# Prologue rework: weight quantisation shared with ScalarE, LayerNorms of the first two chunks reordered around the first down-projection, first softplus inputs moved to the decay banks, first up-projections issued early

A Trainium2 kernel in raw Bass, reviewed for correctness before it was run.

## The reference

~~~python
import numpy as np
import jax
import jax.numpy as jnp
def _softmax(x, axis=-1):
    return jax.nn.softmax(x, axis=axis)
def _gelu(x):
    return jax.nn.gelu(x, approximate=True)
def _silu(x):
    return jax.nn.silu(x)
def _sigmoid(x):
    return jax.nn.sigmoid(x)
def _layernorm(x, axis=-1, eps=1e-05):
    m = jnp.mean(x, axis=axis, keepdims=True)
    v = jnp.var(x, axis=axis, keepdims=True)
    return (x - m) / jnp.sqrt(v + eps)
def _scatter_add(tgt, idx, src, axis=0):
    return tgt.at[idx].add(src)
def _segment_sum(src, seg, n):
    return jax.ops.segment_sum(src, seg, n)
kernel_name = 'mk_macaron_d1_jaxref_r4_6ff480'
def setup_inputs(seed: int=0):
    np.random.seed(seed)
    _w = jnp.asarray
    def _L0_attn_setup():
        import jax, jax.numpy as jnp
        import numpy as np
        B, L, D_INNER, D_STATE, DT_RANK = (4, 256, 512, 16, 128)
        key = jax.random.key(seed)
        ks = jax.random.split(key, 4)
        x = jax.random.normal(ks[0], (B, L, D_INNER), dtype=jnp.float32)
        W_x = jax.random.normal(ks[1], (DT_RANK + 2 * D_STATE, D_INNER), dtype=jnp.float32) * 0.02
        W_dt = jax.random.uniform(ks[2], (D_INNER, DT_RANK), dtype=jnp.float32, minval=-0.1, maxval=0.1)
        b_dt = jax.random.normal(ks[3], (D_INNER,), dtype=jnp.float32) * 0.02
        A_log = jnp.log(jnp.tile(jnp.arange(1, D_STATE + 1, dtype=jnp.float32)[None, :], (D_INNER, 1)))
        D_param = jnp.ones((D_INNER,), dtype=jnp.float32)
        return {'x': x, 'W_x': W_x, 'W_dt': W_dt, 'b_dt': b_dt, 'A_log': A_log, 'D_param': D_param}
    _L0_attn_in = _L0_attn_setup()
    def _L0_ffn_setup():
        import jax, jax.numpy as jnp
        import numpy as np
        EPS = 1e-08
        def _quantize(w):
            gamma = jnp.mean(jnp.abs(w))
            return jnp.clip(jnp.round(w / (gamma + EPS)), -1.0, 1.0)
        def _bitlinear(x, w):
            return jnp.matmul(x, _quantize(w).T)
        key = jax.random.key(seed)
        k1, k2, k3, k4 = jax.random.split(key, 4)
        d, h = (512, 1408)
        x = jax.random.normal(k1, (4, 512, d), dtype=jnp.float32)
        w1 = jax.random.normal(k2, (h, d), dtype=jnp.float32)
        w2 = jax.random.normal(k3, (h, d), dtype=jnp.float32)
        w3 = jax.random.normal(k4, (d, h), dtype=jnp.float32)
        return {'x': x, 'w1': w1, 'w2': w2, 'w3': w3}
    _L0_ffn_in = _L0_ffn_setup()
    _d = {'L0_attn_x': _L0_attn_in['x'], 'L0_attn_W_x': _L0_attn_in['W_x'], 'L0_attn_W_dt': _L0_attn_in['W_dt'], 'L0_attn_b_dt': _L0_attn_in['b_dt'], 'L0_attn_A_log': _L0_attn_in['A_log'], 'L0_attn_D_param': _L0_attn_in['D_param'], 'L0_ffn_w1': _L0_ffn_in['w1'], 'L0_ffn_w2': _L0_ffn_in['w2'], 'L0_ffn_w3': _L0_ffn_in['w3']}
    _x0 = _d['L0_attn_x']
    _d['L0_attn_x'] = jax.random.normal(jax.random.fold_in(jax.random.key(seed), 1), (1, 2048, 512), dtype=_x0.dtype)
    del _x0
    return _d
def reference(L0_attn_x, L0_attn_W_x, L0_attn_W_dt, L0_attn_b_dt, L0_attn_A_log, L0_attn_D_param, L0_ffn_w1, L0_ffn_w2, L0_ffn_w3):
    def _L0_attn_ref(x, W_x, W_dt, b_dt, A_log, D_param):
        import jax, jax.numpy as jnp
        import numpy as np
        B, L, D_INNER, D_STATE, DT_RANK = (4, 256, 512, 16, 128)
        Bn, Ln, Din = x.shape
        xz = jnp.einsum('bld,kd->blk', x, W_x)
        dt_raw = xz[..., :DT_RANK]
        b_ssm = xz[..., DT_RANK:DT_RANK + D_STATE]
        c_ssm = xz[..., DT_RANK + D_STATE:]
        dt = jax.nn.softplus(jnp.einsum('blr,dr->bld', dt_raw, W_dt) + b_dt)
        a = -jnp.exp(A_log)
        d_a = jnp.exp(dt[..., None] * a[None, None])
        dbx = dt[..., None] * b_ssm[:, :, None, :] * x[..., None]
        def step(h, inp):
            da_t, dbx_t, c_t = inp
            h = da_t * h + dbx_t
            y = jnp.einsum('bdn,bn->bd', h, c_t)
            return (h, y)
        h0 = jnp.zeros((Bn, Din, D_STATE), dtype=x.dtype)
        _, ys = jax.lax.scan(step, h0, (jnp.swapaxes(d_a, 0, 1), jnp.swapaxes(dbx, 0, 1), jnp.swapaxes(c_ssm, 0, 1)))
        y = jnp.swapaxes(ys, 0, 1)
        return y + x * D_param
    def _L0_ffn_ref(x, w1, w2, w3):
        import jax, jax.numpy as jnp
        import numpy as np
        EPS = 1e-08
        def _quantize(w):
            gamma = jnp.mean(jnp.abs(w))
            return jnp.clip(jnp.round(w / (gamma + EPS)), -1.0, 1.0)
        def _bitlinear(x, w):
            return jnp.matmul(x, _quantize(w).T)
        x1 = _bitlinear(x, w1)
        x2 = _bitlinear(x, w2)
        hidden = jax.nn.sigmoid(x1) * x2
        return _bitlinear(hidden, w3)
    x = L0_attn_x
    x = x + 0.5 * _L0_ffn_ref(_layernorm(x, axis=-1), L0_ffn_w1, L0_ffn_w2, L0_ffn_w3)
    x = x + _L0_attn_ref(_layernorm(x, axis=-1), L0_attn_W_x, L0_attn_W_dt, L0_attn_b_dt, L0_attn_A_log, L0_attn_D_param)
    x = x + 0.5 * _L0_ffn_ref(_layernorm(x, axis=-1), L0_ffn_w1, L0_ffn_w2, L0_ffn_w3)
    return x
_drawn_inputs = setup_inputs
def setup_inputs(seed=0):
    import zlib
    import numpy as np
    out = dict(_drawn_inputs(seed))
    spreads = {'L0_attn_D_param': (1.0, 0.6)}
    factors = {'L0_attn_W_x': 8.0, 'L0_attn_W_dt': 8.0, 'L0_attn_b_dt': 34.483, 'L0_attn_A_log': 8.0}
    for name, (base, spread) in spreads.items():
        noise = np.random.default_rng([zlib.crc32(name.encode()), seed]).standard_normal(out[name].shape)
        drawn = base * np.exp(spread * noise) if base else spread * noise
        out[name] = jnp.asarray(drawn.astype(out[name].dtype))
    for name, factor in factors.items():
        out[name] = (out[name] * factor).astype(out[name].dtype)
    return out
~~~

## The kernel before

This version passed the check below.

Parts that the change does not touch are left out, as marked.

~~~python
from contextlib import ExitStack
import concourse.bass as bass
from concourse import mybir
F32 = mybir.dt.float32
F16 = mybir.dt.float16
ALU = mybir.AluOpType
ACT = mybir.ActivationFunctionType
P = 128
T, D, H = 2048, 512, 1408
NS, RANK = 16, 128
KD, KH = D // P, H // P
TC = 256
DBX_RING, PROD_RING, X_RING = 3, 3, 3
ROWS = 4
HID_RING = 8
NC = T // TC
BC = 2 * NS
LN_EPS, Q_EPS = 1e-5, 1e-8
X_SCALE = 32.0
HID_SCALE = 2 * X_SCALE
AT_PE = dict(
    up1=[0, 1, 1, 1, 2, 3, 20, 22, 30, 30, 31], down1=[50, 53],
    up2=[53, 60, 70, 70, 70, 71, 72, 80, 92, 112, 123], down2=[151, 153], mean2=30, var2=33, spread2=53,
    mean1=70, var1=71, spread1=73, xz=81, z0=91, z1=93, mean0=131, var0=131, spread0=143)
AT_ACT = dict(
# ... lines 26 to 29 left out
AT_DVE = dict(
# ... lines 31 to 33 left out
AT_POOL = dict(
# ... lines 35 to 38 left out
def macaron(nc, xT, w_xT, w_dtT, b_dt, a_log, d_param, w1T, w2T, w3T, outT):
    ctx = ExitStack()
    with ctx:
        ctx.enter_context(nc.allow_non_contiguous_dma(reason="small per-channel parameters"))
        def sb(name, shape, dt=F32):
            return ctx.enter_context(nc.sbuf_tensor(name, shape, dt))
        def pb(name, shape):
            return ctx.enter_context(nc.psum_tensor(name, shape, F32))
        def sem(name):
            return ctx.enter_context(nc.semaphore(name))
# ... lines 49 to 91 left out
        x_lo = sb("x_lo", [P, 2, KD, TC], F16)
        tanh = sb("tanh", [P, 3, TC])
        hid = sb("hid", [P, HID_RING, TC])
        hid_hi = sb("hid_hi", [P, KH, TC], F16)
        hid_lo = sb("hid_lo", [P, KH, TC], F16)
        dt_raw = sb("dt_raw", [P, TC])
        bc_out = sb("bc_out", [BC, TC])
        bc_dram = nc.dram_tensor("bc_dram", (2, BC, TC), F32, kind="Internal").ap()
        sp_e = sb("sp_e", [P, KD, TC])
        sp_t = sb("sp_t", [P, KD, TC])
        decay = [pb(f"decay{i}", [P, 2, TC]) for i in range(2)]
        states = pb("states", [P, KD, TC])
        work = [pb(f"work{i}", [P, 2, TC]) for i in range(3)]
        stat = pb("stat", [P, 2, TC])
        gamma_bank = decay[0]
        ln0_bank, z1_bank, bc_bank = work[1], work[0], work[2]
        w_loaded = [[sem(f"w{m}_{q}_loaded") for q in range(KD)] for m in range(3)]
        params_loaded = sem("params_loaded")
        x_loaded = [sem("x_even_loaded"), sem("x_odd_loaded")]
        x2_stored = [sem(f"x2_{i}_stored") for i in range(X_RING)]
        consts_ready = sem("consts_ready")
        ident_zeroed, ident_ready = sem("ident_zeroed"), sem("ident_ready")
        abs_summed_act, abs_summed_dve = sem("abs_summed_act"), sem("abs_summed_dve")
        gamma_summed, thr_step = sem("gamma_summed"), sem("thr_step")
        below_ready, quantised = sem("below_ready"), sem("quantised")
        below_pool = sem("below_ready_pool")
        a_exp, a_ready = sem("a_exp"), sem("a_ready")
        ln_mean = [sem(f"ln{i}_mean") for i in range(3)]
        ln_centred = [sem(f"ln{i}_centred") for i in range(3)]
        ln_square = [sem(f"ln{i}_square") for i in range(3)]
        ln_var = [sem(f"ln{i}_var") for i in range(3)]
        ln_std = [sem(f"ln{i}_std") for i in range(3)]
        ln_rstd = [sem(f"ln{i}_rstd") for i in range(3)]
        ln_spread = [sem(f"ln{i}_spread") for i in range(3)]
        ln_out = [sem(f"ln{i}_out") for i in range(3)]
        ln_hi = [sem("ffn1_in_hi"), None, sem("ffn2_in_hi")]
        ln_lo = [sem("ffn1_in_lo"), None, sem("ffn2_in_lo")]
        fold_x = [sem(f"ln{i}_fold_x") for i in range(3)]
        fold_sq = [sem(f"ln{i}_fold_sq") for i in range(3)]
        up_done, tanh_done, hid_done = sem("up_done"), sem("tanh_done"), sem("hid_done")
        hi_done, lo_done = sem("hid_hi_done"), sem("hid_lo_done")
# ... lines 133 to 154 left out
        EVENS, ODDS = NS // 2, NS // 2 - 1
# ... lines 156 to 160 left out
            return (NS - 1) * c + (n if n == 0 else n - 1)
        def prod_user(use):
            c, i = divmod(use, NS - 1)
            return c, (i if i == 0 else i + 1)
        def wait_x1_added(engine, c):
            if first(c):
                engine.wait_ge(first_x1_added, 1)
            else:
                engine.wait_ge(x1_added, 16 * c)
        def which_before(f, which):
            return which if isinstance(f, int) and f in (1, 2 * NC - 1) else 1 - which
        def hid_slot(which, h):
            return (h + which * HID_RING // 2) % HID_RING
        W1_CUT = 5
        W_CUTS = [0, 2, 5, 8, KH]
        W_DVE = [(0, 1), (0, 3)]
        DVE_QUARTERS = [sum(w <= m for w, _ in W_DVE) for m in range(3)]
        ACT_QUARTERS = [KD * (m + 1) - DVE_QUARTERS[m] for m in range(3)]
        def first(c):
            return isinstance(c, int) and c == 0
        def last(c):
            return isinstance(c, int) and c == NC - 1
        def before_last(c):
            return isinstance(c, int) and c == NC - 2
        def scan_all(engine, scan_chunk):
            for c in range(NC):
                scan_chunk(c, c % 2)
        def bcast(row):
            return row.unsqueeze(1).to_broadcast([P, KD, TC])
        def softplus_tail(waits, engine, c, par):
            waits.wait_ge(sp_w, c + 1)
            engine.tensor_tensor(sp_t[:, :, :], sp_e[:, :, :], sp_t[:, :, :], ALU.subtract).then_inc(sp_tail, 1)
            waits.wait_ge(sp_tail, 3 * c + 1)
            waits.wait_ge(sp_ln, c + 1)
            engine.tensor_tensor(sp_t[:, :, :], sp_l, sp_t[:, :, :], ALU.add).then_inc(sp_tail, 1)
            waits.wait_ge(sp_tail, 3 * c + 2)
            engine.tensor_tensor(dt[:, par, :, :], dt[:, par, :, :], sp_t[:, :, :], ALU.add).then_inc(sp_tail, 1)
            waits.wait_ge(sp_tail, 3 * c + 3)
            engine.tensor_tensor(u[:, par, :, :], dt[:, par, :, :], xln[:, :, :], ALU.mult).then_inc(u_done, 1)
        def fold(waits, engine, summed, count, dst, src):
            engine.tensor_tensor(dst[:, 0:2, :], src[:, 0:2, :], src[:, 2:4, :], ALU.add).then_inc(summed, 1)
            waits.wait_ge(summed, 2 * count - 1)
            engine.tensor_tensor(dst[:, 0, :], dst[:, 0, :], dst[:, 1, :], ALU.add).then_inc(summed, 1)
        def weights(m, lo, hi):
            if m < 2:
                return ((q1, q2)[m][:, :, lo * P:hi * P],
# ... lines 207 to 210 left out
        def _(sp):
# ... lines 212 to 215 left out
            def load_x(par, tok):
                nc.sync.dma_start(x_in[:, par, :, :], x_v[:, :, tok]).then_inc(x_loaded[par], 16)
            def load_w(m):
                n_tiles = KD if m < 2 else KH
# ... lines 220 to 229 left out
            load_w(2)
            nc.sync.dma_start(wx[:, :, :], wx_v[:, :, 0:RANK]).then_inc(params_loaded, 16)
            nc.sync.dma_start(wbc[:, :, :], wx_v[:, :, RANK:RANK + BC]).then_inc(params_loaded, 16)
            nc.sync.dma_start(wdt[:, :], w_dtT).then_inc(params_loaded, 16)
            nc.sync.dma_start(a_neg[:, :, :], a_log.rearrange("(k p) n -> p k n", p=P)).then_inc(params_loaded, 16)
            nc.sync.dma_start(bdt[:, :], b_dt.rearrange("(k p) -> p k", p=P)).then_inc(params_loaded, 16)
            nc.sync.dma_start(dpar[:, :], d_param.rearrange("(k p) -> p k", p=P)).then_inc(params_loaded, 16)
            def tokens(c):
                return slice(c * TC, (c + 1) * TC) if isinstance(c, int) else bass.ds(c * TC, TC)
# ... lines 239 to 285 left out
        def _(pe):
# ... lines 287 to 310 left out
            def ffn_up(f, which, h):
# ... lines 312 to 327 left out
                ins.then_inc(up_done, 1)
            def ffn_down(f, which, pair):
                bank = bank_of(which, KH + pair)
                pe.wait_ge(hid_done, KH * f + KH - 2 + pair)
# ... lines 332 to 345 left out
            def project_dt_raw(c):
                pe.wait_ge(ln_out[1], c + 1)
                for k in range(KD):
                    ins = mm(stat[:, 0, :], wx[:, k, :], xln[:, k, :], k == 0, k == KD - 1)
                ins.then_inc(dt_raw_mm, 1)
            def project_bc(c, bank):
                for k in range(KD):
                    ins = mm(bank[0:BC, 1, :], wbc[:, k, :], xln[:, k, :], k == 0, k == KD - 1)
                ins.then_inc(bc_mm, 1)
            def project_dt(c, pair, bank):
                pe.wait_ge(dt_raw_done, c + 1)
                if not first(c):
                    pe.wait_ge(bc_read, c + 1)
                    if pair == 1:
                        pe.wait_ge(z_read, KD * c + 2)
                for j in range(2):
                    m = 2 * pair + j
                    ins = mm(bank[:, j, :], wdt[:, m * P:(m + 1) * P], dt_raw[:, :], True, True)
                ins.then_inc(z_done, 1)
            def gamma_of(m):
                pe.wait_ge(abs_summed_act, ACT_QUARTERS[m])
                pe.wait_ge(abs_summed_dve, DVE_QUARTERS[m])
                if m:
                    pe.wait_ge(thr_step, 3 * m - 2)
                for q in range(KD):
                    ins = mm(gamma_bank[:, 0, m:m + 1], ones[:, :], part_sum[:, m, q:q + 1], q == 0, q == KD - 1)
                ins.then_inc(gamma_summed, 1)
            pe.wait_ge(consts_ready, 3)
            pe.wait_ge(x_loaded[0], 16)
            ln_mean_of(0, 1, x_in[:, 0, :, :])
            ln_var_of(0, 1)
            gamma_of(0)
            pe.wait_ge(ident_ready, 1)
            ln_spread_of(0, 1)
            gamma_of(1)
            pe.wait_ge(ln_hi[0], 1)
            pe.wait_ge(ln_lo[0], 1)
            for h in range(KH):
                if h in W_CUTS:
                    pe.wait_ge(quantised, 3 + W_CUTS.index(h))
                if h == 2:
                    gamma_of(2)
                ffn_up(0, 0, h)
            pe.wait_ge(quantised, 10)
            for pair in range(2):
                ffn_down(0, 0, pair)
            pe.wait_ge(hid_done, KH)
            ln_mean_of(0, 2, None, ln0_bank)
            pe.wait_ge(ln_out[0], 1)
            ln_mean_of(1, 1, None)
            ln_var_of(1, 1, True)
            ln_spread_of(1, 1)
            pe.wait_ge(params_loaded, 16 * 6)
            project_dt_raw(0)
            ln_var_of(0, 2, True, ln0_bank)
            project_dt(0, 0, stat)
            project_dt(0, 1, z1_bank)
            ln_spread_of(0, 2, ln0_bank)
            project_bc(0, bc_bank)
            pe.wait_ge(z_read, KD)
            def beside_scan(c, now):
                if not first(c):
                    if now == AT_PE["mean2"]:
                        if last(c):
                            pe.wait_ge(z_read, KD * NC)
                        else:
                            pe.wait_ge(ln_out[0], c + 2)
                        ln_mean_of(2, c, None)
                    if now == AT_PE["var2"]:
                        ln_var_of(2, c, True)
                    if now == AT_PE["spread2"]:
                        ln_spread_of(2, c)
                if not last(c):
                    if now == AT_PE["mean1"]:
                        pe.wait_ge(down_read, 2 * ffn1_pass(c + 1) + 2)
                        if first(c):
                            pe.wait_ge(z_read, KD)
                        else:
                            pe.wait_ge(ln_out[2], c)
# ... lines 425 to 431 left out
                        project_bc(c + 1, stat)
                    if now == AT_PE["z0"]:
                        project_dt(c + 1, 0, stat)
                    if now == AT_PE["z1"]:
                        project_dt(c + 1, 1, stat)
                if not last(c) and not before_last(c):
                    if now == AT_PE["mean0"]:
                        pe.wait_ge(z_read, KD * (c + 2))
                        ln_mean_of(0, c + 3, None)
                    if now == AT_PE["var0"]:
                        ln_var_of(0, c + 3)
                    if now == AT_PE["spread0"]:
                        ln_spread_of(0, c + 3)
                if not last(c):
                    for h in due(AT_PE["up1"], now):
                        if h == 0:
                            pe.wait_ge(ln_hi[0], c + 2)
                            pe.wait_ge(ln_lo[0], c + 2)
                        ffn_up(ffn1_pass(c + 1), 0, h)
                    for pair in due(AT_PE["down1"], now):
                        ffn_down(ffn1_pass(c + 1), 0, pair)
                if not first(c):
                    for h in due(AT_PE["up2"], now):
                        if h == 0:
                            pe.wait_ge(ln_hi[2], c)
                            pe.wait_ge(ln_lo[2], c)
                        ffn_up(ffn2_pass(c - 1), 1, h)
                    for pair in due(AT_PE["down2"], now):
                        ffn_down(ffn2_pass(c - 1), 1, pair)
            def scan_chunk(c, par):
                for s in range(NS):
# ... lines 463 to 467 left out
            ln_spread_of(2, NC)
            pe.wait_ge(ln_hi[2], NC)
            pe.wait_ge(ln_lo[2], NC)
            for h in range(KH):
                ffn_up(ffn2_pass(NC - 1), 1, h)
# ... lines 473 to 475 left out
        def _(act):
            def ln_square_of(i, count):
                act.wait_ge(ln_centred[i], count)
                nc.scalar.activation(square[i][:, :, :], centred[i][:, :, :], ACT.Square).then_inc(ln_square[i], 1)
            def ln_std_of(i, count, bank=stat):
                act.wait_ge(ln_var[i], count)
                s = 1.0 if i == 1 else 1.0 / X_SCALE
                e = 0 if i == 1 else 1
                nc.scalar.activation(std[i][:, :], bank[:, 1, 0:TC // P], ACT.Sqrt, scale=s * s,
                                     bias=zero_eps[:, e:e + 1]).then_inc(ln_std[i], 1)
            def ln_hi_of(i, count, f):
                act.wait_ge(ln_out[i], count)
                if f is not None:
                    act.wait_ge(up_done, KH * f + KH)
                which = 0 if i == 0 else 1
                nc.scalar.activation(x_hi[:, which, :, :], centred[i][:, :, :], ACT.Copy).then_inc(ln_hi[i], 1)
            def gate(f, which, h):
                if not (isinstance(f, int) and KH * f + h < 3):
                    act.wait_ge(hid_done, KH * f + h - (2 if h > 2 else 0))
                act.wait_ge(up_done, KH * f + h + 1)
                nc.scalar.activation(tanh[:, h % 3, :], bank_of(which, h)[:, 0, :], ACT.Tanh,
                                     scale=0.5 / X_SCALE).then_inc(tanh_done, 1)
            def hidden_hi(f, which, h):
                unit = KH * f + h
                act.wait_ge(hid_done, unit + 1)
                if h == 0 and not (isinstance(f, int) and f == 0):
                    act.wait_ge(down_done, 2 * f)
                nc.scalar.activation(hid_hi[:, h, :], hid[:, hid_slot(which, h), :], ACT.Copy).then_inc(hi_done, 1)
            def read_dt_raw(c):
                act.wait_ge(dt_raw_mm, c + 1)
                if not first(c):
                    act.wait_ge(bc_mm, c + 1)
                nc.scalar.activation(dt_raw[:, :], stat[:, 0, :], ACT.Copy).then_inc(dt_raw_done, 1)
            def read_bc(c, bank=stat):
                act.wait_ge(bc_mm, c + 1)
                if not first(c):
                    act.wait_ge(bc_stored, 16 * c)
                nc.scalar.activation(bc_out[:, :], bank[0:BC, 1, :], ACT.Copy).then_inc(bc_read, 1)
            def d_times_xln(c):
                act.wait_ge(ln_out[1], c + 1)
                if c >= X_RING:
                    act.wait_ge(x2_stored[c % X_RING], 16 * (c // X_RING))
                for m in range(KD):
                    ins = nc.scalar.activation(x2[:, c % X_RING, m, :], xln[:, m, :], ACT.Copy, scale=dpar[:, m:m + 1])
                ins.then_inc(d_xln_done, 1)
            def read_z(c, m, par, bank=stat):
                act.wait_ge(z_done, 2 * c + m // 2 + 1)
                nc.scalar.activation(sp_e[:, m, :], bank[:, m % 2, :], ACT.Abs, bias=bdt[:, m:m + 1])
                nc.scalar.activation(dt[:, par, m, :], bank[:, m % 2, :], ACT.Relu,
                                     bias=bdt[:, m:m + 1]).then_inc(z_read, 1)
            def softplus_logs(c):
                act.wait_ge(z_read, KD * (c + 1))
                nc.scalar.activation(sp_e[:, :, :], sp_e[:, :, :], ACT.Exp, scale=-1.0).then_inc(sp_exp, 1)
                act.wait_ge(sp_exp, c + 1)
                if not first(c):
                    nc.scalar.activation(sp_t[:, :, :], sp_e[:, :, :], ACT.Identity, bias=ones[:, 0:1]).then_inc(sp_plus1, 1)
                    act.wait_ge(sp_plus1, c)
                    nc.scalar.activation(sp_t[:, :, :], sp_t[:, :, :], ACT.Identity, bias=minus_one[:, 0:1]).then_inc(sp_w, 1)
                nc.scalar.activation(sp_l, sp_e[:, :, :], ACT.Ln, bias=ones[:, 0:1]).then_inc(sp_ln, 1)
            def decays(c, n, par, pair):
                g = NS * c + n
                if n == 0 and pair == 0:
                    act.wait_ge(sp_tail, 3 * (c + 1))
                if not (isinstance(g, int) and g == 0):
                    act.wait_ge(scan_done, KD * (g - 1) + 2 * pair + 2)
                for j in range(2):
                    k = 2 * pair + j
# ... lines 543 to 550 left out
            def sum_abs(m, q):
                n_tiles = KD if m < 2 else KH
                width = H if m < 2 else D
                lo, hi = n_tiles * q // KD * width, n_tiles * (q + 1) // KD * width
                act.wait_ge(w_loaded[m][q], 16)
                dump = (q1, q2, q3)[m][:, :, :].rearrange("p a b -> p (a b)")
                nc.scalar.activation(dump[:, lo:hi], w_raw[m][:, lo:hi], ACT.Abs,
                                     accum_out=part_sum[:, m, q:q + 1]).then_inc(abs_summed_act, 1)
            act.wait_ge(consts_ready, 3)
            ln_square_of(0, 1)
            sum_abs(0, 0)
            sum_abs(0, 2)
            ln_std_of(0, 1)
            for q in range(KD):
                sum_abs(1, q)
            ln_hi_of(0, 1, None)
            for q in range(KD):
                sum_abs(2, q)
            for h in range(KH):
                gate(0, 0, h)
                if h:
                    hidden_hi(0, 0, h - 1)
            hidden_hi(0, 0, KH - 1)
            ln_square_of(1, 1)
            ln_std_of(1, 1)
            ln_square_of(0, 2)
            read_dt_raw(0)
            ln_std_of(0, 2, ln0_bank)
            act.wait_ge(params_loaded, 16 * 6)
            nc.scalar.activation(a_neg[:, :, :], a_neg[:, :, :], ACT.Exp).then_inc(a_exp, 1)
            act.wait_ge(a_exp, 1)
            nc.scalar.activation(a_neg[:, :, :], a_neg[:, :, :], ACT.Copy, scale=-1.0).then_inc(a_ready, 1)
            act.wait_ge(a_ready, 1)
            for m in range(KD):
                read_z(0, m, 0, stat if m < 2 else z1_bank)
            read_bc(0, bc_bank)
            softplus_logs(0)
            ln_hi_of(0, 2, 0)
            decays(0, 0, 0, 0)
            decays(0, 0, 0, 1)
            def beside_scan(c, par, now):
                if not first(c):
                    if now == AT_ACT["std2"]:
                        ln_std_of(2, c)
                    if now == AT_ACT["square2"]:
                        ln_square_of(2, c)
                    if now == AT_ACT["x_hi2"]:
                        ln_hi_of(2, c, None if isinstance(c, int) and c == 1 else ffn2_pass(c - 2))
                if not last(c):
                    if now == AT_ACT["std1"]:
                        ln_std_of(1, c + 2)
                    if now == AT_ACT["square1"]:
                        ln_square_of(1, c + 2)
# ... lines 604 to 650 left out
        def _(dve):
# ... lines 652 to 669 left out
            def residual(f, which, pair, dst, src):
                dve.wait_ge(down_done, 2 * f + pair + 1)
                two = slice(2 * pair, 2 * pair + 2)
                nc.vector.scalar_tensor_tensor(out=dst[:, two, :], in0=bank_of(which, KH + pair)[:, :, :], scalar=0.5 / HID_SCALE,
                                               in1=src[:, two, :], op0=ALU.mult, op1=ALU.add).then_inc(down_read, 1)
            def make_first_x1d():
                dve.wait_ge(ln_out[1], 1)
                dve.wait_ge(params_loaded, 16 * 6)
                for m in range(KD):
                    ins = nc.vector.scalar_tensor_tensor(out=x2[:, 0, m, :], in0=xln[:, m, :], scalar=dpar[:, m:m + 1],
                                                         in1=x1[:, m, :], op0=ALU.mult, op1=ALU.add)
                ins.then_inc(first_x1_added, 1)
            def first_softplus_w():
                dve.wait_ge(sp_exp, 1)
                nc.vector.tensor_scalar(sp_t[:, :, :], sp_e[:, :, :], 1.0, -1.0, ALU.add, ALU.add).then_inc(sp_w, 1)
            def scans(c, n, pair):
                g = NS * c + n
# ... lines 687 to 692 left out
                for k in range(2 * pair, 2 * pair + 2):
                    state = 0.0 if first(c) else last_state[:, n, k:k + 1]
                    nc.vector.tensor_tensor_scan(out=states[:, k, :], data0=decay[pair][:, k % 2, :],
                                                 data1=dbx[:, g % DBX_RING, k, :], initial=state,
                                                 op0=ALU.mult, op1=ALU.add).then_inc(scan_done, 1)
            def prod_of(c, n):
                return y[:, 0, :, :] if n == 1 else prod[:, prod_use(c, n) % PROD_RING, :, :]
# ... lines 700 to 721 left out
            nc.vector.memset(zero_eps[:, 0:1], LN_EPS)
            nc.vector.memset(zero_eps[:, 1:2], LN_EPS / (X_SCALE * X_SCALE)).then_inc(consts_ready, 1)
            def threshold(m):
                dve.wait_ge(gamma_summed, m + 1)
                nc.vector.tensor_scalar(gam[:, m:m + 1], gamma_bank[:, 0, m:m + 1], 1.0 / (D * H), Q_EPS, ALU.mult, ALU.add).then_inc(thr_step, 1)
                dve.wait_ge(thr_step, 3 * m + 1)
                nc.vector.tensor_scalar(thr[:, m, 0:1], gam[:, m:m + 1], 0.5, None, ALU.mult).then_inc(thr_step, 1)
                nc.vector.tensor_scalar(thr[:, m, 1:2], gam[:, m:m + 1], -0.5, None, ALU.mult).then_inc(thr_step, 1)
                dve.wait_ge(thr_step, 3 * m + 3)
            centre(0, 1, x_in[:, 0, :, :])
            for m, q in W_DVE:
                dve.wait_ge(w_loaded[m][q], 16)
                nc.vector.tensor_reduce(part_sum[:, m, q:q + 1], w_raw[m][:, q * H:(q + 1) * H], mybir.AxisListType.X, ALU.add,
                                        apply_absolute_value=True).then_inc(abs_summed_dve, 1)
            invert_std(0, 1)
            def quantise(m, piece, lo, hi):
                q, w = weights(m, lo, hi)
                if piece < 8:
                    nc.vector.tensor_scalar(q, w, thr[:, m, 1:2], None, ALU.is_lt).then_inc(below_ready, 1)
                    dve.wait_ge(below_ready, piece + 1)
                else:
                    dve.wait_ge(below_pool, piece - 7)
                nc.vector.scalar_tensor_tensor(out=q, in0=w, scalar=thr[:, m, 0:1], in1=q,
                                               op0=ALU.is_gt, op1=ALU.subtract).then_inc(quantised, 1)
            threshold(0)
            quantise(0, 0, 0, W1_CUT)
            normalise(0, 1, centred[0])
            quantise(0, 1, W1_CUT, KH)
            threshold(1)
            quantise(1, 2, W_CUTS[0], W_CUTS[1])
            quantise(1, 3, W_CUTS[1], W_CUTS[2])
            hidden(0, 0, 0)
            quantise(1, 4, W_CUTS[2], W_CUTS[3])
            threshold(2)
            hidden(0, 0, 1)
            quantise(1, 5, W_CUTS[3], W_CUTS[4])
            hidden(0, 0, 2)
            hidden(0, 0, 3)
            for i in range(4):
                quantise(2, 6 + i, W_CUTS[i], W_CUTS[i + 1])
                for h in range(4 + 2 * i, min(6 + 2 * i, KH)):
                    hidden(0, 0, h)
            for pair in range(2):
                residual(0, 0, pair, x1, x_in[:, 0, :, :])
            dve.wait_ge(down_read, 2)
            fold(dve, nc.vector, fold_x[1], 1, square[1], x1)
            centre(1, 1, x1[:, :, :])
            dve.wait_ge(ln_square[1], 1)
            fold(dve, nc.vector, fold_sq[1], 1, square[1], square[1])
            dve.wait_ge(ln_hi[0], 1)
            dve.wait_ge(ln_lo[0], 1)
            centre(0, 2, x_in[:, 1, :, :], ln0_bank)
            invert_std(1, 1)
            normalise(1, 1, xln)
            make_first_x1d()
            invert_std(0, 2)
            normalise(0, 2, centred[0], ln0_bank)
            first_softplus_w()
            softplus_tail(dve, nc.vector, 0, 0)
            def beside_scan(c, par, now):
                if not first(c):
                    if now == AT_DVE["centre2"]:
                        centre(2, c, x2[:, (c - 1) % X_RING, :, :])
                    if now == AT_DVE["recip2"]:
                        invert_std(2, c)
                    if now == AT_DVE["norm2"]:
                        normalise(2, c, centred[2])
                    for pair in due(AT_DVE["res2"], now):
                        residual(ffn2_pass(c - 1), 1, pair, x2[:, (c - 1) % X_RING, :, :], x2[:, (c - 1) % X_RING, :, :])
                if not last(c):
                    for pair in due(AT_DVE["res1"], now):
                        if pair == 0:
                            wait_x1_added(dve, c)
                        residual(ffn1_pass(c + 1), 0, pair, x1, x_in[:, 1 - par, :, :])
# ... lines 796 to 830 left out
            dve.wait_ge(odd_added, 16 * odds_before(NC - 1, NS - 1))
            nc.vector.tensor_tensor(x2_out, x2_out, y[:, 0, :, :], ALU.add).then_inc(last_sum, 1)
            times_c(NC - 1, NS - 1)
            dve.wait_ge(last_sum, 1)
            nc.vector.tensor_tensor(x2_out, x2_out, prod_of(NC - 1, NS - 2), ALU.add).then_inc(last_sum, 1)
            dve.wait_ge(last_sum, 2)
            dve.wait_ge(prod_done, NS * NC)
            nc.vector.tensor_tensor(x2_out, x2_out, prod_of(NC - 1, NS - 1), ALU.add).then_inc(last_sum, 1)
            dve.wait_ge(last_sum, 3)
            fold(dve, nc.vector, fold_x[2], NC, square[2], x2_out)
            centre(2, NC, x2_out)
            dve.wait_ge(ln_square[2], NC)
            fold(dve, nc.vector, fold_sq[2], NC, square[2], square[2])
            invert_std(2, NC)
            normalise(2, NC, centred[2])
            dve.wait_ge(ln_hi[2], NC)
            nc.vector.tensor_tensor(x_lo[:, 1, :, :], centred[2][:, :, :], x_hi[:, 1, :, :], ALU.subtract).then_inc(ln_lo[2], 1)
            for h in range(KH):
                hidden(ffn2_pass(NC - 1), 1, h)
# ... lines 850 to 852 left out
        def _(pool):
            def ln_lo_of(i, count, f):
                pool.wait_ge(ln_hi[i], count)
                which = 0 if i == 0 else 1
                nc.gpsimd.tensor_tensor(x_lo[:, which, :, :], centred[i][:, :, :], x_hi[:, which, :, :],
                                        ALU.subtract).then_inc(ln_lo[i], 1)
            def hidden_lo(f, which, h):
                unit = KH * f + h
                pool.wait_ge(hi_done, unit + 1)
                nc.gpsimd.tensor_tensor(hid_lo[:, h, :], hid[:, hid_slot(which, h), :], hid_hi[:, h, :], ALU.subtract).then_inc(lo_done, 1)
            def fold_squares(i, count):
                pool.wait_ge(ln_square[i], count)
                fold(pool, nc.gpsimd, fold_sq[i], count, square[i], square[i])
            def times_b(c, n, par):
                g = NS * c + n
                group = g // ROWS
                if n == 0:
                    pool.wait_ge(u_done, c + 1)
                pool.wait_ge(b_loaded[group % 2], 16 * (group // 2 + 1))
                if g >= DBX_RING:
                    pool.wait_ge(scan_done, KD * (g - DBX_RING + 1))
                nc.gpsimd.tensor_tensor(dbx[:, g % DBX_RING, :, :], u[:, par, :, :], bcast(b_row[:, group % 2, n % ROWS, :]),
                                        ALU.mult).then_inc(dbx_done, 1)
            def add_prod(c, n):
                prod_n = prod[:, prod_use(c, n) % PROD_RING, :, :]
                if n % 2 == 0:
                    wait_x1_added(pool, c)
                    if n > 0:
                        pool.wait_ge(even_added, 16 * evens_before(c, n))
                    pool.wait_ge(prod_done, NS * c + n + 1)
                    nc.gpsimd.dma_start(x2[:, c % X_RING, :, :], prod_n, accum_op=ALU.add).then_inc(even_added, 16)
                elif n > 1:
                    if n > 3:
                        pool.wait_ge(odd_added, 16 * odds_before(c, n))
                    pool.wait_ge(prod_done, NS * c + n + 1)
                    nc.gpsimd.dma_start(y[:, 0, :, :], prod_n, accum_op=ALU.add).then_inc(odd_added, 16)
            def add_odds(c):
                pool.wait_ge(even_added, 16 * EVENS * (c + 1))
                pool.wait_ge(odd_added, 16 * ODDS * (c + 1))
                nc.gpsimd.dma_start(x2[:, c % X_RING, :, :], y[:, 0, :, :], accum_op=ALU.add).then_inc(y_added, 16)
            def add_x1(c):
                pool.wait_ge(d_xln_done, c)
                nc.gpsimd.dma_start(x2[:, c % X_RING, :, :], x1[:, :, :], accum_op=ALU.add).then_inc(x1_added, 16)
            nc.gpsimd.memset(ident[:, :], 0.0).then_inc(ident_zeroed, 1)
            pool.wait_ge(ident_zeroed, 1)
            nc.gpsimd.affine_select(out=ident[:, :], in_=ident[:, :], compare_op=ALU.not_equal, fill=1.0,
                                    base=0, pattern=[[-1, P]], channel_multiplier=1).then_inc(ident_ready, 1)
            pool.sem_inc(fold_x[0], 2)
            pool.sem_inc(fold_sq[0], 2)
            ln_lo_of(0, 1, None)
            for h in range(2):
                hidden_lo(0, 0, h)
            pool.wait_ge(thr_step, 9)
            for i in range(2):
                q, w = weights(2, W_CUTS[2 + i], W_CUTS[3 + i])
                nc.gpsimd.tensor_scalar(q, w, thr[:, 2, 1:2], None, ALU.is_lt).then_inc(below_pool, 1)
                for h in range(2 * i + 2, 2 * i + 4):
                    hidden_lo(0, 0, h)
            for h in range(6, KH):
                hidden_lo(0, 0, h)
            pool.wait_ge(ln_var[0], 1)
            pool.wait_ge(x_loaded[1], 16)
            fold(pool, nc.gpsimd, fold_x[0], 2, square[0], x_in[:, 1, :, :])
            fold_squares(0, 2)
            ln_lo_of(0, 2, 0)
            def beside_scan(c, par, now):
                if not first(c):
                    if now == AT_POOL["add_odds"]:
                        add_odds(c - 1)
                    if now == AT_POOL["fold_x2"]:
                        pool.wait_ge(y_added, 16 * c)
                        fold(pool, nc.gpsimd, fold_x[2], c, square[2], x2[:, (c - 1) % X_RING, :, :])
                    if now == AT_POOL["fold_sq2"]:
                        fold_squares(2, c)
                    if now == AT_POOL["x_lo2"]:
                        ln_lo_of(2, c, None)
                if not last(c) and now == AT_POOL["add_x1"]:
                    add_x1(c + 1)
                if not last(c) and now == AT_POOL["softplus"]:
                    softplus_tail(pool, nc.gpsimd, c + 1, 1 - par)
                if not last(c) and not before_last(c):
                    if now == AT_POOL["fold_x0"]:
                        pool.wait_ge(x_loaded[par], 8 * (c + 2 - par) + 16)
                        fold(pool, nc.gpsimd, fold_x[0], c + 3, square[0], x_in[:, par, :, :])
                    if now == AT_POOL["x_lo0"]:
# ... lines 938 to 962 left out
def kernel(L0_attn_x, L0_attn_W_x, L0_attn_W_dt, L0_attn_b_dt, L0_attn_A_log, L0_attn_D_param,
# ... lines 964 to 981 left out
    args = [nc.dram_tensor(name, a.shape, mybir.dt.from_np(a.dtype), kind="ExternalInput").ap()
            for name, a in arrays.items()]
    out = nc.dram_tensor("outT", (D, T), F32, kind="ExternalOutput").ap()
# ... lines 985 to 988 left out
~~~

## The change

The change shortens the stretch before the first scan chunk. ScalarE computes `Sign(w + thr)` for half of w2 and all of w3, so VectorE needs only one `is_gt`/`min` pass for those pieces and GpSimd no longer takes part in quantising. LN0 of chunk 1 is interleaved with the two halves of the first down-projection. LN1 of chunk 0 drops its folds, the first dt projection lands in the idle `decay` banks with Abs on ScalarE and Relu on VectorE, and three up-projections of the next pass run before the scan loop starts.

~~~diff
--- before.py
+++ after.py
@@ -103,9 +103,9 @@
         states = pb("states", [P, KD, TC])
         work = [pb(f"work{i}", [P, 2, TC]) for i in range(3)]
         stat = pb("stat", [P, 2, TC])
         gamma_bank = decay[0]
-        ln0_bank, z1_bank, bc_bank = work[1], work[0], work[2]
+        ln0_bank = work[1]
         w_loaded = [[sem(f"w{m}_{q}_loaded") for q in range(KD)] for m in range(3)]
         params_loaded = sem("params_loaded")
         x_loaded = [sem("x_even_loaded"), sem("x_odd_loaded")]
         x2_stored = [sem(f"x2_{i}_stored") for i in range(X_RING)]
@@ -113,9 +113,9 @@
         ident_zeroed, ident_ready = sem("ident_zeroed"), sem("ident_ready")
         abs_summed_act, abs_summed_dve = sem("abs_summed_act"), sem("abs_summed_dve")
         gamma_summed, thr_step = sem("gamma_summed"), sem("thr_step")
         below_ready, quantised = sem("below_ready"), sem("quantised")
-        below_pool = sem("below_ready_pool")
+        sign_ready, first_relu = sem("sign_ready"), sem("first_relu")
         a_exp, a_ready = sem("a_exp"), sem("a_ready")
         ln_mean = [sem(f"ln{i}_mean") for i in range(3)]
         ln_centred = [sem(f"ln{i}_centred") for i in range(3)]
         ln_square = [sem(f"ln{i}_square") for i in range(3)]
@@ -172,8 +172,11 @@
         def hid_slot(which, h):
             return (h + which * HID_RING // 2) % HID_RING
         W1_CUT = 5
         W_CUTS = [0, 2, 5, 8, KH]
+        W2_READY = [2, 4, 5, 6]
+        BY_SIGN = 2
+        UP_EARLY = 3
         W_DVE = [(0, 1), (0, 3)]
         DVE_QUARTERS = [sum(w <= m for w, _ in W_DVE) for m in range(3)]
         ACT_QUARTERS = [KD * (m + 1) - DVE_QUARTERS[m] for m in range(3)]
         def first(c):
@@ -381,29 +384,34 @@
             pe.wait_ge(ln_hi[0], 1)
             pe.wait_ge(ln_lo[0], 1)
             for h in range(KH):
                 if h in W_CUTS:
-                    pe.wait_ge(quantised, 3 + W_CUTS.index(h))
+                    pe.wait_ge(quantised, W2_READY[W_CUTS.index(h)])
                 if h == 2:
                     gamma_of(2)
                 ffn_up(0, 0, h)
-            pe.wait_ge(quantised, 10)
-            for pair in range(2):
-                ffn_down(0, 0, pair)
             pe.wait_ge(hid_done, KH)
             ln_mean_of(0, 2, None, ln0_bank)
+            pe.wait_ge(quantised, 10)
+            ffn_down(0, 0, 0)
+            ln_var_of(0, 2, True, ln0_bank)
+            ffn_down(0, 0, 1)
+            ln_spread_of(0, 2, ln0_bank)
             pe.wait_ge(ln_out[0], 1)
-            ln_mean_of(1, 1, None)
-            ln_var_of(1, 1, True)
+            pe.wait_ge(down_read, 2)
+            ln_mean_of(1, 1, x1)
+            ln_var_of(1, 1)
             ln_spread_of(1, 1)
+            pe.wait_ge(ln_hi[0], 2)
+            pe.wait_ge(ln_lo[0], 2)
+            ffn_up(1, 0, 0)
             pe.wait_ge(params_loaded, 16 * 6)
             project_dt_raw(0)
-            ln_var_of(0, 2, True, ln0_bank)
-            project_dt(0, 0, stat)
-            project_dt(0, 1, z1_bank)
-            ln_spread_of(0, 2, ln0_bank)
-            project_bc(0, bc_bank)
-            pe.wait_ge(z_read, KD)
+            project_dt(0, 0, decay[0])
+            project_dt(0, 1, decay[1])
+            project_bc(0, stat)
+            for h in range(1, UP_EARLY):
+                ffn_up(1, 0, h)
             def beside_scan(c, now):
                 if not first(c):
                     if now == AT_PE["mean2"]:
                         if last(c):
@@ -443,8 +451,10 @@
                     if now == AT_PE["spread0"]:
                         ln_spread_of(0, c + 3)
                 if not last(c):
                     for h in due(AT_PE["up1"], now):
+                        if first(c) and h < UP_EARLY:
+                            continue
                         if h == 0:
                             pe.wait_ge(ln_hi[0], c + 2)
                             pe.wait_ge(ln_lo[0], c + 2)
                         ffn_up(ffn1_pass(c + 1), 0, h)
@@ -565,28 +575,41 @@
                 sum_abs(1, q)
             ln_hi_of(0, 1, None)
             for q in range(KD):
                 sum_abs(2, q)
+            def sign(m, lo, hi, n):
+                act.wait_ge(thr_step, 3 * m + 3)
+                act.wait_ge(abs_summed_act, ACT_QUARTERS[m])
+                q, w = weights(m, lo, hi)
+                nc.scalar.activation(q, w, ACT.Sign, bias=thr[:, m, 0:1]).then_inc(sign_ready, 1)
+            for i in range(BY_SIGN, 4):
+                sign(1, W_CUTS[i], W_CUTS[i + 1], i)
             for h in range(KH):
                 gate(0, 0, h)
                 if h:
                     hidden_hi(0, 0, h - 1)
+                if 1 <= h <= 4:
+                    sign(2, W_CUTS[h - 1], W_CUTS[h], h)
+                if h == 6:
+                    act.wait_ge(params_loaded, 16 * 6)
+                    nc.scalar.activation(a_neg[:, :, :], a_neg[:, :, :], ACT.Exp).then_inc(a_exp, 1)
+                    act.wait_ge(a_exp, 1)
+                    nc.scalar.activation(a_neg[:, :, :], a_neg[:, :, :], ACT.Copy, scale=-1.0).then_inc(a_ready, 1)
             hidden_hi(0, 0, KH - 1)
+            ln_square_of(0, 2)
+            ln_std_of(0, 2, ln0_bank)
+            ln_hi_of(0, 2, 0)
             ln_square_of(1, 1)
             ln_std_of(1, 1)
-            ln_square_of(0, 2)
-            read_dt_raw(0)
-            ln_std_of(0, 2, ln0_bank)
-            act.wait_ge(params_loaded, 16 * 6)
-            nc.scalar.activation(a_neg[:, :, :], a_neg[:, :, :], ACT.Exp).then_inc(a_exp, 1)
-            act.wait_ge(a_exp, 1)
-            nc.scalar.activation(a_neg[:, :, :], a_neg[:, :, :], ACT.Copy, scale=-1.0).then_inc(a_ready, 1)
+            act.wait_ge(dt_raw_mm, 1)
+            nc.scalar.activation(dt_raw[:, :], stat[:, 0, :], ACT.Copy).then_inc(dt_raw_done, 1)
+            for m in range(KD):
+                act.wait_ge(z_done, m // 2 + 1)
+                nc.scalar.activation(sp_e[:, m, :], decay[m // 2][:, m % 2, :], ACT.Abs, bias=bdt[:, m:m + 1]).then_inc(z_read, 1)
+            softplus_logs(0)
+            read_bc(0)
             act.wait_ge(a_ready, 1)
-            for m in range(KD):
-                read_z(0, m, 0, stat if m < 2 else z1_bank)
-            read_bc(0, bc_bank)
-            softplus_logs(0)
-            ln_hi_of(0, 2, 0)
+            act.wait_ge(first_relu, KD)
             decays(0, 0, 0, 0)
             decays(0, 0, 0, 1)
             def beside_scan(c, par, now):
                 if not first(c):
@@ -733,51 +756,57 @@
                 dve.wait_ge(w_loaded[m][q], 16)
                 nc.vector.tensor_reduce(part_sum[:, m, q:q + 1], w_raw[m][:, q * H:(q + 1) * H], mybir.AxisListType.X, ALU.add,
                                         apply_absolute_value=True).then_inc(abs_summed_dve, 1)
             invert_std(0, 1)
-            def quantise(m, piece, lo, hi):
+            def quantise(m, nth, lo, hi):
                 q, w = weights(m, lo, hi)
-                if piece < 8:
-                    nc.vector.tensor_scalar(q, w, thr[:, m, 1:2], None, ALU.is_lt).then_inc(below_ready, 1)
-                    dve.wait_ge(below_ready, piece + 1)
-                else:
-                    dve.wait_ge(below_pool, piece - 7)
+                nc.vector.tensor_scalar(q, w, thr[:, m, 1:2], None, ALU.is_lt).then_inc(below_ready, 1)
+                dve.wait_ge(below_ready, nth)
                 nc.vector.scalar_tensor_tensor(out=q, in0=w, scalar=thr[:, m, 0:1], in1=q,
                                                op0=ALU.is_gt, op1=ALU.subtract).then_inc(quantised, 1)
+            def quantise_signed(m, nth, lo, hi):
+                q, w = weights(m, lo, hi)
+                dve.wait_ge(sign_ready, nth)
+                nc.vector.scalar_tensor_tensor(out=q, in0=w, scalar=thr[:, m, 0:1], in1=q,
+                                               op0=ALU.is_gt, op1=ALU.min).then_inc(quantised, 1)
+            def first_relu_of(m):
+                dve.wait_ge(z_done, m // 2 + 1)
+                nc.vector.tensor_scalar(dt[:, 0, m, :], decay[m // 2][:, m % 2, :], bdt[:, m:m + 1], 0.0,
+                                        ALU.add, ALU.max).then_inc(first_relu, 1)
             threshold(0)
-            quantise(0, 0, 0, W1_CUT)
+            quantise(0, 1, 0, W1_CUT)
             normalise(0, 1, centred[0])
-            quantise(0, 1, W1_CUT, KH)
             threshold(1)
             quantise(1, 2, W_CUTS[0], W_CUTS[1])
-            quantise(1, 3, W_CUTS[1], W_CUTS[2])
+            quantise(0, 3, W1_CUT, KH)
+            quantise(1, 4, W_CUTS[1], W_CUTS[2])
             hidden(0, 0, 0)
-            quantise(1, 4, W_CUTS[2], W_CUTS[3])
+            quantise_signed(1, 1, W_CUTS[2], W_CUTS[3])
             threshold(2)
             hidden(0, 0, 1)
-            quantise(1, 5, W_CUTS[3], W_CUTS[4])
+            quantise_signed(1, 2, W_CUTS[3], W_CUTS[4])
             hidden(0, 0, 2)
             hidden(0, 0, 3)
             for i in range(4):
-                quantise(2, 6 + i, W_CUTS[i], W_CUTS[i + 1])
+                quantise_signed(2, 3 + i, W_CUTS[i], W_CUTS[i + 1])
                 for h in range(4 + 2 * i, min(6 + 2 * i, KH)):
                     hidden(0, 0, h)
-            for pair in range(2):
-                residual(0, 0, pair, x1, x_in[:, 0, :, :])
-            dve.wait_ge(down_read, 2)
-            fold(dve, nc.vector, fold_x[1], 1, square[1], x1)
-            centre(1, 1, x1[:, :, :])
-            dve.wait_ge(ln_square[1], 1)
-            fold(dve, nc.vector, fold_sq[1], 1, square[1], square[1])
             dve.wait_ge(ln_hi[0], 1)
             dve.wait_ge(ln_lo[0], 1)
             centre(0, 2, x_in[:, 1, :, :], ln0_bank)
+            residual(0, 0, 0, x1, x_in[:, 0, :, :])
+            invert_std(0, 2)
+            residual(0, 0, 1, x1, x_in[:, 0, :, :])
+            normalise(0, 2, centred[0], ln0_bank)
+            centre(1, 1, x1[:, :, :])
             invert_std(1, 1)
             normalise(1, 1, xln)
             make_first_x1d()
-            invert_std(0, 2)
-            normalise(0, 2, centred[0], ln0_bank)
+            dve.wait_ge(params_loaded, 16 * 6)
+            for m in range(KD):
+                first_relu_of(m)
             first_softplus_w()
+            dve.wait_ge(first_relu, KD)
             softplus_tail(dve, nc.vector, 0, 0)
             def beside_scan(c, par, now):
                 if not first(c):
                     if now == AT_DVE["centre2"]:
@@ -899,21 +928,14 @@
                                     base=0, pattern=[[-1, P]], channel_multiplier=1).then_inc(ident_ready, 1)
             pool.sem_inc(fold_x[0], 2)
             pool.sem_inc(fold_sq[0], 2)
             ln_lo_of(0, 1, None)
-            for h in range(2):
+            for h in range(KH):
                 hidden_lo(0, 0, h)
-            pool.wait_ge(thr_step, 9)
-            for i in range(2):
-                q, w = weights(2, W_CUTS[2 + i], W_CUTS[3 + i])
-                nc.gpsimd.tensor_scalar(q, w, thr[:, 2, 1:2], None, ALU.is_lt).then_inc(below_pool, 1)
-                for h in range(2 * i + 2, 2 * i + 4):
-                    hidden_lo(0, 0, h)
-            for h in range(6, KH):
-                hidden_lo(0, 0, h)
-            pool.wait_ge(ln_var[0], 1)
-            pool.wait_ge(x_loaded[1], 16)
-            fold(pool, nc.gpsimd, fold_x[0], 2, square[0], x_in[:, 1, :, :])
+                if h == 6:
+                    pool.wait_ge(ln_var[0], 1)
+                    pool.wait_ge(x_loaded[1], 16)
+                    fold(pool, nc.gpsimd, fold_x[0], 2, square[0], x_in[:, 1, :, :])
             fold_squares(0, 2)
             ln_lo_of(0, 2, 0)
             def beside_scan(c, par, now):
                 if not first(c):
~~~

## The check

The check is the build for the chip, then a run in the instruction-level simulator with its race detector on. The run must end, and the outputs must be finite and agree with the reference within bounds. The ways it can end:

A. it passes
B. a data race: two accesses to the same memory (SBUF, PSUM or DRAM) that nothing orders, a PSUM bank conflict among them
C. a semaphore race: a wait that different increments can meet, or an increment or clear that is not ordered with a wait and can change what the wait sees
D. deadlock or hang: instructions wait on each other for ever, whether the build finds the cycle, the simulator stops, or the run times out
E. NaN or inf turns up in an output or on the way
F. wrong values: finite, but they differ from the reference by more than the check allows
G. a read of memory that was never written or still holds another tile's data, or an access out of bounds
H. the build refuses the kernel: no space, an operand or instruction that the hardware rules do not allow, or a check of the builder such as low-precision accumulation
I. the chip stops the program with an error

## The review, before the run

**Quantise counts.** `below_ready` is raised only by `quantise` with nth 1, 2, 3, 4 in program order. `quantised` goes 1 (w1 0–5), 2 (w2 0–2), 3 (w1 5–11), 4 (w2 2–5), 5 and 6 (signed w2), 7–10 (w3). `W2_READY = [2, 4, 5, 6]` matches at h = 0, 2, 5, 8. At h = 5 the second w1 piece is covered, since 5 > 3. `sign_ready` gets 2 + 4 increments against waits 1–6, over matching ranges.

**Sign numerics.** For w < -thr the result is min(0, -1) = -1. Inside the band it is min(0, 1) = 0, and above it min(1, 1) = 1. At w = -thr it is min(0, 0) = 0. The sum w + thr is exact near its zero, so no sign flips. `sign` waits `thr_step` 3m+3. It also waits `abs_summed_act` 6 or 10, which covers the dump that `sum_abs` left in the same q.

**Cycle through threshold(2).** ScalarE stops in `sign(2, ...)` at h = 1 until `thr_step` 9. VectorE needs `gamma_summed` 3, and PE reaches `gamma_of(2)` after `quantised` 4 and two up-projections. None of these needs gate(2), so there is no cycle.

**LN0 count 2.** PE runs mean, down 0, var, down 1, spread. VectorE runs centre, residual 0, invert, residual 1, normalise. ScalarE runs square, std, hi. Pool folds x after `hidden_lo` 6 and folds squares later. Each wait points backwards. The `sem_inc(fold_x[0], 2)` and `sem_inc(fold_sq[0], 2)` still give the folds their 3 and 4. `work[1]` is free at `hid_done` KH and differs from both down banks, as it already did.

**LN1 count 1 without folds.** PE waits `down_read` 2 before reading x1. VectorE's `centre(1, 1, ...)` follows through `ln_mean[1]`. If the loop still folded LN1, `fold_x[1]` or `fold_sq[1]` would now be two short and hang. The loop's mean1 waits for `down_read` directly, which fits an unfolded x1, and no LN1 fold appears in Pool's visible slots. The LN1 var line is not shown.

**stat.** dt_raw goes to `stat[:, 0]`, and `project_bc(0, stat)` comes after `project_dt`, which waits `dt_raw_done`. PE therefore does not write the bank under ScalarE's read. `read_bc(0)` now reads stat, after the Abs reads, so `z_read` 4 alone no longer proves stat free at mean1 of chunk 0. `down_read` 4 does: it needs the gates of pass 1, which follow `read_bc` in ScalarE's stream.

**Early ups.** `ln_hi[0]` 2, `ln_lo[0]` 2 and `down_read` 2 free all three work banks and x_hi/x_lo. The loop skips exactly h < 3 for chunk 0, so `up_done` totals hold.

**decay banks.** The last gamma read precedes `quantised` 10, which PE has waited for. Before `decays(0, 0, 0, 0)` overwrites them, ScalarE has waited `z_read` 4 for its own reads, `first_relu` 4 for VectorE's, and `sp_tail` 3. VectorE waits `first_relu` KD before adding into dt.

**Least trusted place.** `first_relu_of` and ScalarE's Abs both wait only for `z_done` m//2 + 1, then read the same `decay[m // 2]` bank. Nothing orders the two, and they very likely overlap. The Trainium skill's "PSUM — Partial Sum Buffer" says two engines on one bank and quadrant collide on silicon, reads against reads included. As a memory race it is harmless, because neither access writes. The check is a simulator with a race detector. The old code's `bc_mm` and `thr_step` guards prove care only about PE writing under a reader. Whether a read pair is flagged decides this version.

**Weight staging.** If w_raw shares space with loop buffers, the writes of dt by VectorE and of sp_e and square[1] by ScalarE all come after the last quantise, through PE's `quantised` 10. `tensor_scalar` with one pointer and one immediate, and Sign with a pointer bias, are ordinary forms.

Chances: A 0.64, B 0.20, C 0.02, D 0.06, E 0.01, F 0.03, G 0.01, H 0.02, I 0.01.

Forecast: A

## The result

The version failed with a data race.

~~~text
PsumBankConflict: PSUM bank conflict (core 0): Activation READ(decay0) and the earlier DVE READ(decay0) both use PSUM bank 0, partitions 0-31, and nothing orders them: the earlier instruction is DVE instruction #58 and engine Activation is only synchronized with DVE instructions through #52. Two engines may not access one 2048-byte PSUM bank within the same 32-partition quadrant at the same time, reads included and whether or not their bytes overlap (here partitions 0-127 on DVE and 0-127 on Activation): the bank is one single-ported RAM per partition and the hardware does not arbitrate. On trn2 the NEFF runs to completion and NRT reports TRAINIUM_NC_ERROR_TYPE_PSUM_COLLISION (NRT_EXEC_COMPLETED_WITH_ERR, code 1004), a colliding read can return corrupted data and a colliding Activation or DVE write is mostly dropped; measured for every pairing of a PE write, an Activation read or write and a DVE read or write in one block, clean across quadrants and across banks. Order the two with a semaphore wait, or put them on different banks. (neuron-cc's scheduler fences such pairs, in a pass concourse does not run; Tile serializes the accesses to each PSUM bank.)
Prior Instruction I-7577 : DVE TensorScalarPtr wait:S[z_done]>=1 out=[dt.float32@shared_set+7424:[[16896, 128], [1, 256]]] in=[dt.float32@decay0_set+256:[[512, 128], [1, 256]], dt.float32@bdt_set+1:[[4, 128], [1, 1]], 0] op0=AluOpType.add reverse0=False op1=AluOpType.max reverse1=False apply_transpose=False is_tensor_scalar_addr=False is_scalar_tensor_tensor=False is_tensor_tensor_scan=False negate_second_output=False  update:S[first_relu]++1
Current Instruction I-5493 : ACT Activation wait:S[z_done]>=1 out=[dt.float32@sp_e_set:[[1024, 128], [1, 256]]] in=[dt.float32@decay0_set:[[512, 128], [1, 256]], dt.float32@bdt_set:[[4, 128], [1, 1]], 1, 0] func=ActivationFunctionType.Abs  update:S[z_read]++1
~~~

## The repair

A later version passed the same check. Against the failing version:

~~~diff
--- before.py
+++ after.py
@@ -763,19 +763,19 @@
                 dve.wait_ge(below_ready, nth)
                 nc.vector.scalar_tensor_tensor(out=q, in0=w, scalar=thr[:, m, 0:1], in1=q,
                                                op0=ALU.is_gt, op1=ALU.subtract).then_inc(quantised, 1)
             def quantise_signed(m, nth, lo, hi):
                 q, w = weights(m, lo, hi)
                 dve.wait_ge(sign_ready, nth)
                 nc.vector.scalar_tensor_tensor(out=q, in0=w, scalar=thr[:, m, 0:1], in1=q,
                                                op0=ALU.is_gt, op1=ALU.min).then_inc(quantised, 1)
             def first_relu_of(m):
-                dve.wait_ge(z_done, m // 2 + 1)
+                dve.wait_ge(z_read, 2 * (m // 2) + 2)
                 nc.vector.tensor_scalar(dt[:, 0, m, :], decay[m // 2][:, m % 2, :], bdt[:, m:m + 1], 0.0,
                                         ALU.add, ALU.max).then_inc(first_relu, 1)
             threshold(0)
             quantise(0, 1, 0, W1_CUT)
             normalise(0, 1, centred[0])
             threshold(1)
             quantise(1, 2, W_CUTS[0], W_CUTS[1])
             quantise(0, 3, W1_CUT, KH)
             quantise(1, 4, W_CUTS[1], W_CUTS[2])
~~~

## Why

**The fault.** The change splits the first chunk's dt read between two engines. The old prologue called `read_z`, which ran both Abs and Relu on ScalarE, so the two reads of a bank were ordered by one instruction stream. The new code keeps Abs there:

`nc.scalar.activation(sp_e[:, m, :], decay[m // 2][:, m % 2, :], ACT.Abs, bias=bdt[:, m:m + 1]).then_inc(z_read, 1)`

It moves the Relu to VectorE, in `first_relu_of`, which reads `decay[m // 2][:, m % 2, :]` behind `dve.wait_ge(z_done, m // 2 + 1)`. The Abs waits `act.wait_ge(z_done, m // 2 + 1)`. The same PE increment releases both readers, and neither waits for the other.

**The bank.** `decay[i]` has shape `[P, 2, TC]` in fp32. That is 2 × 256 × 4 = 2048 bytes per partition, exactly one bank. m = 0 and m = 1 are the two halves of the bank of `decay[0]`, and m = 2 and m = 3 those of `decay[1]`. Any Abs with m below 2 therefore shares a bank with any Relu with m below 2, even where the columns differ.

**The message.** The ScalarE instruction reads `decay0_set` at offset 0 with `bdt_set` at 0, so it is the Abs for m = 0. The VectorE instruction reads `decay0_set+256` with `bdt_set+1`, so it is the Relu for m = 1. Their bytes are disjoint, and the tool says it objects "whether or not their bytes overlap". Both carry `wait:S[z_done]>=1`.

ScalarE knows VectorE's progress only through #52, and the Relu is #58. The gap of six fits the four instructions of `make_first_x1d` followed by the Relus for m = 0 and m = 1. #52 would then be the end of `normalise(1, 1, xln)`, which reaches ScalarE through PE. That reading is an inference, since `normalise` is not printed.

`act.wait_ge(first_relu, KD)` does not help. It stands after the Abs reads, so it cannot order them; it orders what follows, the two `decays` calls among them.

**The repair.** One line changes: the VectorE wait becomes `dve.wait_ge(z_read, 2 * (m // 2) + 2)`. In this prologue `z_read` rises once per Abs, in order of m. For m = 0 and 1 the wait is for 2, when both Abs of `decay[0]` are complete. For m = 2 and 3 it is for 4, when both Abs of `decay[1]` are complete.

Waiting for one Abs only would not suffice, because the Abs for m = 1 could still meet the Relu for m = 0.

The dropped `z_done` wait is still implied. Each Abs counted in `z_read` had itself waited for `z_done` 1 or 2, and `z_done` rises on the second matmul of each pair. No cycle appears, because the Abs loop waits for nothing of VectorE's Relus. The Relus on `decay[0]` may still overlap the Abs on `decay[1]`, which is a different bank.

This is a cure and not a way around the checker: the two engines' reads of each bank are now truly ordered. The repair holds no unrelated line.

**Not settled.** The printed message names one conflict. By the same code `decay[1]` was exposed in the same way, and the repair covers it, but no run shows a report for it. How far the two reads would overlap in time is not shown either. The rest of the change, Sign quantisation and early up-projections included, stands in the version that passed.

## On a chip

Yes, if the two reads overlap in time: the Trainium skill's page "PSUM — Partial Sum Buffer" gives VectorE-read against ScalarE-read on one bank and quadrant as a measured collision, with wrong data mostly returned to the readers and the run ending with status 1004. Corrupted reads here would enter `sp_e` or `dt`, and through them the first chunk's decays. No chip run of this kernel is shown, so whether they would overlap there is not known.

## The review in hindsight

The review found the very pair of lines and chose another letter. It wrote that `first_relu_of` and the Abs "then read the same `decay[m // 2]` bank" and that "Nothing orders the two", and it cited the rule that reads collide with reads.

It went wrong in the weighing. "As a memory race it is harmless, because neither access writes" holds for ordinary memory, but does not answer the bank rule of the page it had just cited. It then left open whether the race detector holds a read pair to that rule, although outcome B of the check names a PSUM bank conflict, and gave B only 0.20.

The support it offered was weak. That the old guards concern PE writing under a reader is no evidence that read pairs are exempt. In the passing code `read_dt_raw` waits, for chunks after the first, for `bc_mm` before it reads `stat[:, 0, :]`, although `project_bc` writes `[0:BC, 1, :]` of that bank. Disjoint columns were thus already ordered by bank. The old `read_z` also kept both reads of a bank on one engine, and the change ended exactly that for the first chunk.

With an unordered same-bank pair in hand and a stated rule against it, the forecast should have been B.

## What to carry to other kernels

When a change moves one of two readers of a PSUM tile to another engine, check the order between the two readers and not only between writer and reader. Two waits on the same producer semaphore give no order between their waiters. Work out which banks the tile occupies in bytes, since two engines' unordered accesses to the two halves of one 2048-byte bank conflict within a 32-partition quadrant even with disjoint columns. Let the second engine wait for the first engine's completion count over the whole bank, as `z_read` 2 and 4 do here.
